# A change to a kernel

A Trainium2 kernel in raw Bass. Each change is traced through the code before it is run; then its result is given, and at the end why.

## The inputs

From the reference program:

~~~python
kernel_name = 'mk_flamingo_gated_d4_seqx_r4_754fd3'
~~~

The reference program's inputs, by name, type and shape:

~~~text
x: float32 [2, 1024, 256]
ctx_1024: float32 [2, 77, 256]
fside_BxSxS2_0: float32 [2, 1024, 77]
mask_Bx1xSxS2_ff0: float32 [2, 1, 1024, 77]
mask_Bx1x1xS2_ff0: float32 [2, 1, 1, 77]
mask_Bx1xSxS2_ik1: int32 [2, 1, 1024, 77]
g_xattn: float32 [4]
g_ffn: float32 [4]
L0_xattn_wq: float32 [256, 16, 64]
L0_xattn_wk: float32 [256, 16, 64]
L0_xattn_wv: float32 [256, 16, 64]
L0_xattn_wo: float32 [16, 64, 256]
L0_ffn_qweights: int32 [6, 256, 256]
L0_ffn_scales: float32 [6, 256, 16]
L0_ffn_biases: float32 [6, 256]
L0_ffn_lora_a: float32 [6, 32, 256]
L0_ffn_lora_b: float32 [6, 256, 32]
L0_ffn_ln_gamma: float32 [3, 256]
L0_ffn_ln_beta: float32 [3, 256]
L1_xattn_Wq: float32 [4, 256, 16, 64]
L1_xattn_Wk: float32 [4, 256, 16, 64]
L1_xattn_Wv: float32 [4, 256, 16, 64]
L1_xattn_Wo: float32 [4, 16, 64, 256]
L1_xattn_Wth: float32 [4, 1, 32]
L1_xattn_bth: float32 [4, 32]
L1_xattn_Wto: float32 [4, 32, 1]
L1_xattn_bto: float32 [4, 1]
L1_xattn_Wf1: float32 [4, 256, 1024]
L1_xattn_bf1: float32 [4, 1024]
L1_xattn_Wf2: float32 [4, 1024, 256]
L1_xattn_bf2: float32 [4, 256]
L1_ffn_gate_w: float32 [8, 256]
L1_ffn_gate_b: float32 [8]
L1_ffn_rms_w: float32 [8]
L1_ffn_w1: float32 [8, 256, 512]
L1_ffn_b1: float32 [8, 512]
L1_ffn_w2: float32 [8, 512, 256]
L1_ffn_b2: float32 [8, 256]
L2_xattn_Wv: float32 [16, 16]
L2_xattn_Wk: float32 [16, 16]
L2_xattn_Wq: float32 [16, 16]
L2_xattn_Wo: float32 [256, 256]
L2_xattn_bo: float32 [256]
L2_ffn_gate_w: float32 [256, 8]
L2_ffn_sh_gate: float32 [256, 512]
L2_ffn_sh_up: float32 [256, 512]
L2_ffn_sh_down: float32 [512, 256]
L2_ffn_rt_gate: float32 [8, 256, 512]
L2_ffn_rt_up: float32 [8, 256, 512]
L2_ffn_rt_down: float32 [8, 512, 256]
L3_xattn_Wq: float32 [256, 256]
L3_xattn_bq: float32 [256]
L3_xattn_Wk: float32 [256, 256]
L3_xattn_bk: float32 [256]
L3_xattn_Wv: float32 [256, 256]
L3_xattn_bv: float32 [256]
L3_xattn_Wo: float32 [256, 256]
L3_xattn_bo: float32 [256]
L3_ffn_g1: float32 [256]
L3_ffn_g2: float32 [256]
L3_ffn_w_down: float32 [256, 128]
L3_ffn_wq: float32 [128, 128]
L3_ffn_wk: float32 [128, 128]
L3_ffn_wv: float32 [128, 128]
L3_ffn_w_up: float32 [128, 256]
L3_ffn_router_w: float32 [256, 8]
L3_ffn_w1: float32 [8, 256, 512]
L3_ffn_w2: float32 [8, 512, 256]
L3_ffn_w3: float32 [8, 256, 512]
~~~

## The kernel

This version passes the check below. Parts that the changes do not touch are left out, as marked.

~~~python
from contextlib import ExitStack
import numpy as np
import concourse.bass as bass
from concourse import mybir
from concourse.alu_op_type import AluOpType as ALU
F32 = mybir.dt.float32
I32 = mybir.dt.int32
ACT = mybir.ActivationFunctionType
AX = mybir.AxisListType
P = 128
B, S, D = 2, 1024, 256
KD = D // P
TB = S // P
NT = B * TB
H, S2 = 16, 77
HK = H * S2
CH = -(-HK // P)
LASTROWS = HK - (CH - 1) * P
HE = H * 64
NTE = HE // P
PAIR = 2 * S2
VPAD = P + PAIR + P
CTX = B * S2
E, F = 8, 512
FC = F // P
GRP = 512
TG = GRP // P
NG = NT // TG
NEG = -1.0e30
BANK = 512
HD3 = 8
STOP = None
class Queue:
    def __init__(self, eng, sem, step=1):
        self.eng, self.sem, self.step, self.count, self.seen = eng, sem, step, 0, {}
    def wait(self, *marks):
        for mark in marks:
            if mark is None:
                continue
            queue, value = mark
            if self.seen.get(id(queue), 0) < value:
                self.eng.wait_ge(queue.sem, value)
                self.seen[id(queue)] = value
    def mark(self, ins):
        ins.then_inc(self.sem, self.step)
        self.count += self.step
        return (self, self.count)
    def last(self):
        return (self, self.count) if self.count else None
    def __call__(self, build, *after):
        self.wait(self.last(), *after)
        return self.mark(build(self.eng))
class Lane(Queue):
    def __init__(self, sem):
        super().__init__(None, sem, 16)
def program(nc, a, out):
    with ExitStack() as ctx:
        build(nc, ctx, a, out)
def build(nc, ctx, a, out):
    def sb(name, shape, dt=F32):
        return ctx.enter_context(nc.sbuf_tensor(name, shape, dt))
    def sem(name):
        return ctx.enter_context(nc.semaphore(name))
    def scratch(name, shape):
        return nc.dram_tensor(name, shape, F32, kind="Internal").ap()
    PE = Queue(nc.tensor, sem("pe_done"))
    V = Queue(nc.vector, sem("vector_done"))
    A = Queue(nc.scalar, sem("scalar_done"))
    G = Queue(nc.gpsimd, sem("gpsimd_done"))
    SP = Queue(nc.sync, sem("sync_unused"))
    dma_lanes = dma_a, dma_b, dma_c, dma_d, dma_e, dma_f = [Lane(sem(f"dma_{n}_landed")) for n in "abcdef"]
    lanes = [PE, V, A, G, *dma_lanes]
    def load(lane, dst, src, *after, columns=False):
        SP.wait(*after)
        return lane.mark(SP.eng.dma_start(dst, src, allow_slow_non_contiguous=columns))
    ahead = dma_f
    def fence(spare=None):
        for lane in dma_lanes:
            if lane is not spare:
                SP.wait(lane.last())
        for q in (PE, V, A, G):
            q.wait(q.last())
        nc.all_engine_barrier()
        for q in lanes:
            if q.count and q is not spare:
                nc.vector.sem_clear(q.sem)
        nc.all_engine_barrier()
        for q in lanes:
            if q is not spare:
                q.count = 0
        for q in (PE, V, A, G, SP):
            q.seen = {}
    x = sb("x", [P, NT, D])
    inner = sb("inner", [P, NT, D])
    Kt = sb("Kt", [P, B, KD, HK])
    Vt = sb("Vt", [P, B, CH, D])
    weights = sb("weights", [P, 4 * 2048])
    prep = sb("prep", [P, 2048 + NTE * B * PAIR + B * NTE * VPAD])
    shared = sb("shared", [P, 2 * HK + 2 * CH * P])
    prob = shared[:, 0:2 * HK].rearrange("p (n c) -> p n c", n=2)
# ... lines 101 to 103 left out
    ctxT = sb("ctxT", [P, KD, CTX])
    ident = sb("ident", [P, P])
    block = sb("block", [P, 8])
    ones = sb("ones", [P, P])
# ... lines 108 to 118 left out
    psum = ctx.enter_context(nc.psum_tensor("psum", [P, 8, BANK], F32))
    flat = psum[:, :, :].rearrange("p b c -> p (b c)")
    sT = inner[:, :, :].rearrange("p t d -> p (t d)").rearrange("p (k n) -> p k n", k=KD)
    def bcast(src, n):
        return src.rearrange("(o n) -> o n", o=1).to_broadcast([P, n])
    fside = sb("fside", [P, NT, S2])
    for bt in range(B):
# ... lines 126 to 148 left out
    fence()
    def statistics(src, inside=None, outside=None):
        for t in range(NT):
            V.wait(V.last())
            V.mark(nc.vector.bn_stats(bn6[:, t, :], src[:, t, :]))
        V.wait(V.last())
        for t in range(NT):
            V.mark(nc.vector.bn_aggr(meanvar[:, t, :], bn6[:, t, :]))
        reciprocal_root(meanvar[:, :, 1], inside, outside)
    def reciprocal_root(var, inside, outside):
        V(lambda e: e.tensor_scalar(rstd[:, :], var, inside or 0.0, None, ALU.add))
        r = A(lambda e: e.activation(rstd[:, :], rstd[:, :], ACT.Sqrt), V.last())
        V.wait(r)
        if outside:
            V(lambda e: e.tensor_scalar(rstd[:, :], rstd[:, :], outside, None, ALU.add))
        V(lambda e: e.reciprocal(rstd[:, :], rstd[:, :]))
    def normalise(dst, src, t, *after):
        return V(lambda e: e.tensor_scalar(dst, src[:, t, :], meanvar[:, t, 0:1], rstd[:, bass.ds(t, 1)],
                                           ALU.subtract, ALU.mult), *after)
    def turn(src, dst_psum, *after):
        PE.wait(*after)
        for k in range(KD):
            ins = nc.tensor.transpose(dst_psum[:, k * P:(k + 1) * P], src[:, k * P:(k + 1) * P],
                                      ident[:, :])
        return PE.mark(ins)
    class Ring:
        def __init__(self, banks):
            self.banks, self.free, self.n = banks, [None] * len(banks), -1
        def take(self):
            self.n = (self.n + 1) % len(self.banks)
            return self.banks[self.n], self.free[self.n]
        def give(self, mark):
            self.free[self.n] = mark
    WqT = prep[:, 0:2048].rearrange("p (t d) -> p t d", t=NTE)
# ... lines 183 to 185 left out
    def clear_expanded():
        half = prep.shape[1] // 2
        G(lambda e: e.memset(prep[:, 0:half], 0.0))
        V(lambda e: e.memset(prep[:, half:], 0.0))
        fence()
    def prepare_wide(wq, wk, wv, wo, filler):
# ... lines 192 to 198 left out
        lo = load(dma_d, Wo, wo)
        ring = Ring(list(range(8)))
        for w, landed, scale, dst in ((Wk, lk, 0.125, lambda t, i: kexp[64 * i:64 * i + 64, t, :, S2 * i:S2 * i + S2]),
                                      (Wv, lv, 1.0, lambda t, i: vexp[64 * i:64 * i + 64, :, t, P + S2 * i:P + S2 * i + S2])):
            for t in range(NTE):
                bank, free = ring.take()
                PE.wait(landed, free)
                for k in range(KD):
                    ins = nc.tensor.matmul(psum[:, bank, 0:CTX], w[:, k, t * P:(t + 1) * P], ctxT[:, k, :],
# ... lines 208 to 235 left out
        for bt in range(B):
            for c in range(0, CH, 2):
                bank, free = ring.take()
                PE.wait(lo, free)
                for i in range(2):
                    pairs = [t for t in range(NTE) if t * PAIR < (c + i + 1) * P and (t + 1) * PAIR > (c + i) * P]
# ... lines 242 to 252 left out
        ring = Ring([4, 5, 6, 7])
# ... lines 254 to 270 left out
        for bt in range(B):
# ... lines 272 to 281 left out
    WIDE = [[(n * BANK, min(BANK, HK - n * BANK), [(0, n * BANK), (1, n * BANK)])] for n in range(3)]
    HALF = 8 * S2
    NARROW = [[(0, BANK, [(0, 0)])],
              [(BANK, HALF - BANK, [(0, BANK)]), (HALF, 2 * BANK - HALF, [(1, 0)])],
              [(2 * BANK, HK - 2 * BANK, [(1, 2 * BANK - HALF)])]]
    def attention(stream, pieces, scale, biased, gate, project=None, out_bias=None):
        with nc.Fori(0, B) as bt:
            free_s = [None, None]
# ... lines 290 to 295 left out
            def normal(t):
                return normalise(xn[:, t % 2, :], stream, bt * TB + t, xn_read[t % 2])
            def turned(t, n):
                par = t % 2
                so = flat[:, (6 + par) * BANK:(6 + par) * BANK + D]
                tr = turn(xn[:, par, :], so, n, xt_read[par])
                xn_read[par] = tr
                cp = A(lambda e: e.copy(xnTt[:, par, :, :].rearrange("p k c -> p (k c)"), so), tr, lhs_read[par])
                if project is not None:
                    cp = project(par, so, cp)
                xt_read[par] = cp
                return cp
            def scores(t, cp):
                par = t % 2
                lhs = xnTt if project is None else qTt
                PE.wait(cp, free_s[par])
                for bank in pieces:
                    for at, cols, parts in bank:
                        for k, src in parts:
                            ins = nc.tensor.matmul(flat[:, par * 3 * BANK + at:par * 3 * BANK + at + cols],
                                                   lhs[:, par, k, :], Kt[:, bt, k, src:src + cols],
                                                   start=(k == parts[0][0]), stop=(k == parts[-1][0]))
                lhs_read[par] = PE.mark(ins)
                return lhs_read[par]
            def softmax(t, m):
# ... lines 321 to 333 left out
                return ex
            def share(t, ex):
                par = t % 2
                Pb = prob[:, par, :].rearrange("p (h c) -> p h c", h=H)
                total = row[:, par, H:2 * H]
                V(lambda e: e.tensor_reduce(total, Pb, AX.X, ALU.add), ex)
                V(lambda e: e.reciprocal(total, total))
                return V(lambda e: e.tensor_tensor(Pb, Pb, total.unsqueeze(2).to_broadcast([P, H, S2]), ALU.mult))
            def outputs(t, ready):
# ... lines 343 to 356 left out
                free_s[par] = cp
                PE.wait(cp, free_o[par])
                o = flat[:, (6 + par) * BANK + D:(6 + par) * BANK + 2 * D]
                for c in range(CH):
# ... lines 361 to 367 left out
            def residual(t, m):
                o = flat[:, (6 + t % 2) * BANK + D:(6 + t % 2) * BANK + 2 * D]
                tile = bt * TB + t
                free_o[t % 2] = V(lambda e: e.scalar_tensor_tensor(stream[:, tile, :], o, gate, stream[:, tile, :],
                                                                   ALU.mult, ALU.add), m)
# ... lines 373 to 389 left out
    def slot(s):
        w = weights[:, s * 3072:(s + 1) * 3072]
        return (w[:, 0:1024].rearrange("p (k f) -> p k f", k=KD), w[:, 1024:2048].rearrange("p (k f) -> p k f", k=KD),
                w[:, 2048:3072].rearrange("p (f d) -> p f d", f=FC))
# ... lines 394 to 396 left out
    def fresh_state():
        return {"ring": Ring([0, 1, 2, 3]), "hid": [None] * 4, "y": [None, None], "n": 0, "tmp": [None, None]}
    def experts(acc, slots, func, gated, xT, gate_of, state=None):
        state = state or fresh_state()
        hring = state["ring"]
        def first(s, landed, g, f):
            w1, w3, _ = slot(s)
            n = state["n"]
            state["n"] += 1
            outs = []
            for w in ((w1, w3) if gated else (w1,)):
                bank, free = hring.take()
                i = hring.n
                PE.wait(free, landed)
                for k in range(KD):
                    ins = nc.tensor.matmul(psum[:, bank, :], w[:, k, f * P:(f + 1) * P],
# ... lines 413 to 429 left out
        def second(s, g, f, n, ready):
            _, _, w2 = slot(s)
            y = flat[:, (4 + 2 * (g % 2)) * BANK:(6 + 2 * (g % 2)) * BANK]
            PE.wait(ready, state["y"][g % 2] if f == 0 else None)
            for t in range(TG):
                ins = nc.tensor.matmul(y[:, t * D:(t + 1) * D], hidden[:, n % 4, t * P:(t + 1) * P], w2[:, f, :],
# ... lines 436 to 445 left out
        for s, landed in slots:
# ... lines 447 to 452 left out
        second(*behind)
    def fetch_expert(lane, s, w1, w3, w2, b1, *after):
        to1, to3, to2 = slot(s)
        load(lane, to1, w1.rearrange("(k p) f -> p k f", p=P), *after)
        if w3 is not None:
            load(lane, to3, w3.rearrange("(k p) f -> p k f", p=P))
        if b1 is not None:
            load(lane, bias1[:, s, :], b1.rearrange("(f p) -> p f", p=P), columns=True)
        return load(lane, to2, w2.rearrange("(f p) d -> p f d", p=P))
    def expert_pairs(acc, fetch, func, gated, xT, gate_of):
        with nc.Fori(0, E // 2) as i:
            state = fresh_state()
            got1 = fetch(dma_b, 1, 2 * i + 1)
            experts(acc, [(0, None)], func, gated, xT, lambda s, tile: gate_of(2 * i, tile), state)
            fetch(dma_a, 0, (2 * i + 2) % E, PE.last(), A.last())
            experts(acc, [(1, got1)], func, gated, xT, lambda s, tile: gate_of(2 * i + 1, tile), state)
            fence()
    def feed_input(src, dst, per_tile=None, gain=None):
        with nc.Fori(0, B) as bt:
            xn_read = [None, None]
            read = [None, None]
            for t in range(TB):
# ... lines 475 to 479 left out
                xn_read[par] = tr
                A.wait(tr)
                if gain is None:
                    read[par] = A(lambda e: e.copy(dst[:, :, bass.ds(tile * P, P)],
# ... lines 484 to 495 left out
    def router(with_bias, gain=None):
        def work(tile, par, bank, after):
            A.wait(after)
            if gain is None:
                A(lambda e: e.copy(xnTt[:, par, :, :].rearrange("p k c -> p (k c)"), bank[:, 0:D]))
# ... lines 501 to 512 left out
    def over(v):
        return v.unsqueeze(2).to_broadcast([P, NT, E])
    def first_best(best, scores_, top, order):
        V(lambda e: e.tensor_reduce(top, scores_, AX.X, ALU.max))
        V(lambda e: e.tensor_tensor(best, scores_, over(top), ALU.is_equal))
        V(lambda e: e.tensor_tensor(best, best, order.unsqueeze(1).to_broadcast([P, NT, E]), ALU.mult))
        V(lambda e: e.tensor_reduce(rank[:, :], best, AX.X, ALU.max))
        V(lambda e: e.tensor_tensor(best, best, over(rank[:, :]), ALU.is_equal))
# ... lines 521 to 524 left out
    def descending():
        for e_ in range(E):
            G(lambda e: e.memset(order[:, e_:e_ + 1], float(E - e_)))
    def finish():
        o = None
        for bt in range(B):
            o = load(dma_a, out[bt].rearrange("(t p) d -> p t d", p=P), x[:, bt * TB:(bt + 1) * TB, :])
        SP.wait(o)
    def head64(ap):
        return ap.rearrange("(k p) n h -> p k (n h)", p=P)
    def begins(stage):
        return STOP is None or (STOP[1] < stage <= STOP[0])
# ... lines 537 to 544 left out
    def quantised_ffn():
        NL, R = 6, 32
        WT = weights[:, 0:NL * 2 * D].rearrange("p (j k o) -> p j k o", j=NL, k=KD)
# ... lines 548 to 569 left out
        ring = Ring([0, 1, 2, 3, 4, 5, 6, 7])
# ... lines 571 to 573 left out
        for n in range(2 * NL):
# ... lines 575 to 578 left out
            cp = A(lambda e: e.copy(lbT[:, i, :], psum[0:R, bank, 0:P]), m, lb_read[i])
            PE.wait(cp)
            lora = PE.mark(nc.tensor.matmul(psum[:, bank, D:2 * D], lbT[:, i, :], la[:, j, :], start=True, stop=True))
            lb_read[i] = lora
# ... lines 583 to 591 left out
        with nc.Fori(0, 3) as blk:
            turned_tile = [xnTt[:, 0], xnTt[:, 1], qTt[:, 0], qTt[:, 1]]
            for layer in range(2):
                ring = Ring([0, 1, 2, 3, 4, 5, 6, 7])
                lhs_read = [None] * 4
                waiting = []
                def product(t, bank, cp):
                    PE.wait(cp)
                    y = psum[:, bank, D:2 * D]
                    nc.tensor.matmul(y, ones[0:1, :], brow[:, 2 * blk + layer, :], start=True, stop=False)
# ... lines 602 to 612 left out
                for t in range(NT):
# ... lines 614 to 618 left out
                    else:
# ... lines 620 to 622 left out
                        for k in range(KD):
                            cp = A(lambda e: e.activation(turned_tile[t % 4][:, k, :], psum[:, bank, k * P:(k + 1) * P],
                                                          ACT.Gelu, bias=beta[:, bass.ds(blk, 1), k],
                                                          scale=gamma[:, bass.ds(blk, 1), k]), tr, lhs_read[t % 4])
                    waiting.append((t, bank, cp))
                    if len(waiting) > 2:
                        product(*waiting.pop(0))
# ... lines 630 to 640 left out
    def decoder():
        K = 32
# ... lines 643 to 653 left out
            def vector_of(name, n):
                return a[name][layer].rearrange("(o n) -> o n", o=1).to_broadcast([P, n])
# ... lines 656 to 668 left out
            def distance_step():
                if len(steps) == K:
                    return
                j = len(steps)
                steps.append(j)
                r = prob[:, j % 2, :]
                m = A(lambda e: e.activation(r, flat_side, ACT.Relu, scale=wth[:, j:j + 1], bias=bth[:, j:j + 1]),
                      got, used[j % 2])
                used[j % 2] = V(lambda e: e.scalar_tensor_tensor(flat_bias, r, wto[:, j:j + 1], flat_bias,
                                                                 ALU.mult, ALU.add), m)
# ... lines 679 to 703 left out
    def one_gate_experts():
        gw = small[0:E, 600:600 + D]
        b2 = small[0:E, 600:600 + D]
        def fetch(lane, s, e, *after):
            return fetch_expert(lane, s, a["L1_ffn_w1"][e], None, a["L1_ffn_w2"][e], a["L1_ffn_b1"][e], *after)
        fetch(ahead, 0, 0)
# ... lines 710 to 745 left out
    if begins(3):
        one_gate_experts()
    def block_diagonal(dst, lhs, rhs, bank, landed):
        PE.wait(landed)
        m = PE.mark(nc.tensor.matmul(psum[:, bank, 0:P], lhs, rhs, start=True, stop=True))
        b3 = block[:, :].unsqueeze(2).to_broadcast([P, 8, 16])
        V(lambda e: e.tensor_tensor(dst.rearrange("p (h c) -> p h c", h=8),
                                    psum[:, bank, 0:P].rearrange("p (h c) -> p h c", h=8), b3, ALU.mult), m)
    def shared_head_attention():
# ... lines 755 to 780 left out
        def projection(n):
            def of(dst, g):
                PE.wait(V.last())
                return PE.mark(nc.tensor.matmul(dst, bd[:, n, :], ctxT[:, g, :], start=True, stop=True))
            return of
# ... lines 786 to 790 left out
    def best_expert():
        def fetch(lane, s, e, *after):
            return fetch_expert(lane, s, a["L2_ffn_rt_gate"][e], a["L2_ffn_rt_up"][e], a["L2_ffn_rt_down"][e], None, *after)
        fetch(ahead, 0, 0)
# ... lines 795 to 808 left out
        feed_input(x, sT)
        experts(x, [(1, None)], ACT.Silu, True, lambda s: xnT, lambda s, tile: tanh_g[:, 6:7])
        fence()
        expert_pairs(x, fetch, ACT.Silu, True, lambda s: sT, lambda e, tile: gates[:, tile, bass.ds(e, 1)])
    if begins(5):
        best_expert()
    def biased_attention():
        w = [weights[:, n * KD * D:(n + 1) * KD * D].rearrange("p (k d) -> p k d", k=KD) for n in range(4)]
        kv_bias = weights[:, 2400:2404]
        bq = weights[:, 2404:2406]
        bo = weights[0:1, 2410:2410 + D]
        for n, name in enumerate(("Wq", "Wk", "Wv", "Wo")):
            got = load(dma_a, w[n], a["L3_xattn_" + name].rearrange("(k p) d -> p k d", p=P))
        for g in range(KD):
            for n, name in enumerate(("bk", "bv")):
                load(dma_b, kv_bias[:, 2 * g + n:2 * g + n + 1],
                     a["L3_xattn_" + name][g * P:(g + 1) * P].rearrange("(p o) -> p o", o=1), columns=True)
            load(dma_b, bq[:, g:g + 1], a["L3_xattn_bq"][g * P:(g + 1) * P].rearrange("(p o) -> p o", o=1), columns=True)
        got_b = load(dma_b, bo, a["L3_xattn_bo"].rearrange("(o d) -> o d", o=1))
        statistics(x, 1e-5)
        V.wait(got_b)
        def projection(n):
            def of(dst, g):
                PE.wait(got)
                for k in range(KD):
                    ins = nc.tensor.matmul(dst, w[n][:, k, g * P:(g + 1) * P], ctxT[:, k, :], start=(k == 0), stop=(k == KD - 1))
                return PE.mark(ins)
            return of
        prepare_narrow(projection(1), projection(2), w[3], got, kv_bias)
        fence()
        q_read = [None, None]
        def project(par, so, after):
            PE.wait(after)
            for g in range(KD):
                for k in range(KD):
                    ins = nc.tensor.matmul(so[:, g * P:(g + 1) * P], w[0][:, k, g * P:(g + 1) * P], xnTt[:, par, k, :],
                                           start=(k == 0), stop=(k == KD - 1))
            m = PE.mark(ins)
            for g in range(KD):
                r = A(lambda e: e.activation(qTt[:, par, g, :], so[:, g * P:(g + 1) * P], ACT.Identity,
                                             bias=bq[:, g:g + 1]), m)
            return r
        attention(x, NARROW, 0.25, False, tanh_g[:, 3:4], project=project, out_bias=bo)
    if begins(6):
        biased_attention()
    def latent_block():
        L = H * HD3
        EPS = 1e-5
        q_dram = scratch("q_heads", (B * H, HD3, S))
        k_dram = scratch("k_heads", (B * H, HD3, S))
        heads = weights[0:HD3 + 1, 0:4 * S].rearrange("p (n s c) -> p n s c", n=2, s=2)
        values = weights[:, 4096:4096 + NT * H * 9].rearrange("p (t h c) -> p t h c", t=NT, h=H)
        small_w = weights[:, 6400:8192]
        PT_COLS = sum(S - j * P for j in range(TB))
        expT = prep[:, 0:2 * PT_COLS].rearrange("p (n c) -> p n c", n=2)
        Kflat = Kt[:, :, :, :].rearrange("p b k c -> p (b k c)")
        cosT, sinT = Kflat[:, 0:S], Kflat[:, S:2 * S]
        causal = Kflat[:, 2 * S:3 * S]
        causalT = Kflat[:, 4 * S:4 * S + P]
        mrow = Kflat[0:TB, 3 * S + 256:3 * S + 256 + 2 * P].rearrange("p (n c) -> p n c", n=2)
        Vflat = Vt[:, :, :, :].rearrange("p b c d -> p (b c d)")
        qT, kT = Vflat[:, 0:NT * P], Vflat[:, NT * P:2 * NT * P]
        cT = Vflat[:, 2 * NT * P:2 * NT * P + 2 * GRP].rearrange("p (n c) -> p n c", n=2)
        wd = prep[:, 0:KD * L].rearrange("p (k l) -> p k l", k=KD)
        wqkv = prep[:, 256:256 + 5 * L].rearrange("p (n l) -> p n l", n=5)
        w_up = small_w[:, 0:D]
        gain = small_w[:, 256:260].rearrange("p (n k) -> p n k", n=2)
        rope = prep[:, 1024:1024 + 4 * GRP].rearrange("p (n c) -> p n c", n=4)
        junk = bias[:, :, :].rearrange("p t s -> p (t s)")[:, 0:S]
        attended = shared[:, 0:NT * L].rearrange("p (t l) -> p t l", t=NT)
        maxima = row[:, :, 0:TB]
        shares = row[:, :, 16:16 + TB]
        load(dma_a, cosT, a["rope_cos"])
        load(dma_a, sinT, a["rope_sin"])
        load(dma_b, wd, a["L3_ffn_w_down"].rearrange("(k p) l -> p k l", p=P))
        for n, name in enumerate(("wq", "wk", "wv")):
            load(dma_b, wqkv[:, n, :], a["L3_ffn_" + name])
        load(dma_b, w_up, a["L3_ffn_w_up"])
        for n, name in enumerate(("g1", "g2")):
            got = load(dma_b, gain[:, n, :], a["L3_ffn_" + name].rearrange("(k p) -> p k", p=P), columns=True)
        load(dma_c, w_gate, a["L3_ffn_router_w"].rearrange("(k p) e -> p k e", p=P))
        descending()
        G(lambda e: e.memset(causal, 0.0))
        G(lambda e: e.affine_select(out=causal[:, S - P:S], in_=causal[:, S - P:S], compare_op=ALU.is_ge, fill=NEG,
                                    base=0, pattern=[[-1, P]], channel_multiplier=1))
        G(lambda e: e.memset(causalT, 0.0))
        G(lambda e: e.affine_select(out=causalT, in_=causalT, compare_op=ALU.is_ge, fill=NEG, base=0,
                                    pattern=[[1, P]], channel_multiplier=-1))
        G(lambda e: e.memset(values[:, :, :, :].rearrange("p t h c -> p (t h c)"), 1.0))
        G(lambda e: e.memset(heads[:, :, :, :].rearrange("p n s c -> p (n s c)"), 1.0))
        statistics(x, 1e-5)
        for t in range(NT):
            normalise(inner[:, t, :], x, t)
        def mean_square_statistics():
            statistics(inner, EPS)
            sq = top_a[:, :]
            V(lambda e: e.tensor_tensor(sq, meanvar[:, :, 0], meanvar[:, :, 0], ALU.mult))
            V(lambda e: e.tensor_tensor(meanvar[:, :, 1], meanvar[:, :, 1], sq, ALU.add))
            reciprocal_root(meanvar[:, :, 1], EPS, None)
            V(lambda e: e.memset(meanvar[:, :, 0], 0.0))
        mean_square_statistics()
        for n in range(2):
            w = wqkv[:, n, :].rearrange("p (j two) -> p j two", two=2)
            sw = wqkv[:, 3 + n, :].rearrange("p (j two) -> p j two", two=2)
            V(lambda e: e.tensor_scalar(sw[:, :, 0], w[:, :, 1], -1.0, None, ALU.mult), got)
            V(lambda e: e.tensor_scalar(sw[:, :, 1], w[:, :, 0], 1.0, None, ALU.mult))
        fence()
        feed_input(inner, xnT, gain=gain[:, 0, :])
        cT_read = None
        for g in range(NG):
            par = g % 2
            for k in range(KD):
                ins = nc.tensor.matmul(psum[:, 0, :], wd[:, k, :], xnT[:, k, g * GRP:(g + 1) * GRP],
                                       start=(k == 0), stop=(k == KD - 1))
            cp = A(lambda e: e.copy(cT[:, par, :], psum[:, 0, :]), PE.mark(ins))
            PE.wait(cp, cT_read)
            for n, w in enumerate((0, 3, 1, 4)):
                m = PE.mark(nc.tensor.matmul(psum[:, 1 + n, :], wqkv[:, w, :], cT[:, par, :], start=True, stop=True))
            for t in range(TG):
                mv = PE.mark(nc.tensor.matmul(psum[:, 5, t * P:(t + 1) * P], cT[:, par, t * P:(t + 1) * P],
                                              wqkv[:, 2, :], start=True, stop=True))
            at = (g * GRP) % S
            for n, dst in ((0, qT), (2, kT)):
                V(lambda e: e.tensor_tensor(rope[:, n, :], psum[:, 1 + n, :], cosT[:, at:at + GRP], ALU.mult), m)
                V(lambda e: e.tensor_tensor(rope[:, n + 1, :], psum[:, 2 + n, :], sinT[:, at:at + GRP], ALU.mult))
                V(lambda e: e.tensor_tensor(dst[:, g * GRP:(g + 1) * GRP], rope[:, n, :], rope[:, n + 1, :], ALU.add))
            cT_read = A(lambda e: e.copy(values[:, g * TG:(g + 1) * TG, :, 0:HD3],
                                         psum[:, 5, :].rearrange("p (t h c) -> p t h c", t=TG, h=H)), mv)
            PE.wait(V.last(), cT_read)
        for n, (src, dst) in enumerate(((qT, q_dram), (kT, k_dram))):
            for bt in range(B):
                load(dma_a, dst[bt * H:(bt + 1) * H].rearrange("h c s -> (h c) s"), src[:, bt * S:(bt + 1) * S], V.last())
        fence()
        def fetch_head(lane, slot_, index, *after):
            load(lane, heads[0:HD3, 0, slot_, :], q_dram[index], *after)
            return load(lane, heads[0:HD3, 1, slot_, :], k_dram[index])
        for s in range(2):
            fetch_head(dma_a, s, s)
        fence()
        start = [sum(S - i * P for i in range(j)) for j in range(TB)]
        with nc.Fori(0, B * H // 2) as i:
            free = [None, None]
            n = 0
            def score_maxima(s):
                nonlocal n
                for t in range(TB):
                    cols = (t + 1) * P
                    base = (n % 2) * 2 * BANK
                    PE.wait(free[n % 2])
                    for at in range(0, cols, BANK):
                        w = min(BANK, cols - at)
                        ins = nc.tensor.matmul(flat[:, base + at:base + at + w], heads[0:HD3, 0, s, t * P:(t + 1) * P],
                                               heads[0:HD3, 1, s, at:at + w], start=True, stop=True)
                    m = PE.mark(ins)
                    free[n % 2] = V(lambda e: e.tensor_tensor_reduce(
                        junk[:, 0:cols], flat[:, base:base + cols], causal[:, S - cols:S], 1.0, -3.0e38,
                        ALU.add, ALU.max, maxima[:, s, t:t + 1]), m)
                    n += 1
                return V.last()
            def maxima_row(s, m):
                PE.wait(m, A.last())
                tr = PE.mark(nc.tensor.transpose(psum[0:TB, 7, s * P:(s + 1) * P], maxima[:, s, :], ident[:, :]))
                cp = A(lambda e: e.mul(mrow[:, s, :], psum[0:TB, 7, s * P:(s + 1) * P], -1.0), tr)
                return load((dma_c, dma_d)[s], heads[HD3:HD3 + 1, 0, s, :], mrow[:, s, :], cp)
            ring = Ring([4, 5, 6])
            def exponentials(s, landed):
                for j in range(TB):
                    for at in range(j * P, S, BANK):
                        w = min(BANK, S - at)
                        bank, fr = ring.take()
                        PE.wait(landed, fr)
                        m = PE.mark(nc.tensor.matmul(psum[:, bank, 0:w], heads[:, 1, s, j * P:(j + 1) * P],
                                                     heads[:, 0, s, at:at + w], start=True, stop=True))
                        to = start[j] + at - j * P
                        if at == j * P:
                            m = V(lambda e: e.tensor_tensor(psum[:, bank, 0:P], psum[:, bank, 0:P], causalT, ALU.add), m)
                        ex = A(lambda e: e.activation(expT[:, s, to:to + w], psum[:, bank, 0:w], ACT.Exp,
                                                      scale=float(HD3) ** -0.5), m)
                        ring.give(ex)
                return PE.last()
            def weigh(s):
                PE.wait(A.last(), free[0], free[1])
                o = psum[:, 2 * s, 0:TB * 9].rearrange("p (t c) -> p t c", c=9)
                for t in range(TB):
                    for j in range(t + 1):
                        at = start[j] + (t - j) * P
                        ins = nc.tensor.matmul(o[:, t, :], expT[:, s, at:at + P],
                                               values[:, (i // 8) * TB + j, (2 * i + s) % H, :],
                                               start=(j == 0), stop=(j == t))
                m = PE.mark(ins)
                V(lambda e: e.reciprocal(shares[:, s, :], o[:, :, HD3]), m)
                dst = attended.rearrange("p (b t) (h c) -> p b t h c", b=B, h=H)[:, i // 8, :, (2 * i + s) % H, :]
                V(lambda e: e.tensor_tensor(dst, o[:, :, 0:HD3], shares[:, s, :].unsqueeze(2).to_broadcast([P, TB, HD3]),
                                            ALU.mult))
            m0 = score_maxima(0)
            m1 = score_maxima(1)
            r0 = maxima_row(0, m0)
            r1 = maxima_row(1, m1)
            for s, r in ((0, r0), (1, r1)):
                read = exponentials(s, r)
                fetch_head((dma_a, dma_b)[s], s, (2 * i + 2 + s) % (B * H), read)
            weigh(0)
            weigh(1)
            fence()
        oT_read, free = [None, None], [None, None]
        for t in range(NT):
            par = t % 2
            bank = psum[:, par, :]
            PE.wait(free[par])
            tr = PE.mark(nc.tensor.transpose(bank[:, 0:P], attended[:, t, :], ident[:, :]))
            cp = A(lambda e: e.copy(xnTt[:, par, 0, :], bank[:, 0:P]), tr, oT_read[par])
            PE.wait(cp)
            m = PE.mark(nc.tensor.matmul(bank[:, D:2 * D], xnTt[:, par, 0, :], w_up, start=True, stop=True))
            oT_read[par] = m
            free[par] = V(lambda e: e.tensor_tensor(inner[:, t, :], bank[:, D:2 * D], inner[:, t, :], ALU.add), m)
        mean_square_statistics()
        gain2 = small[:, 600:602]
        V(lambda e: e.tensor_copy(gain2, gain[:, 1, :]))
        fence()
        def fetch(lane, s, e, *after):
            return fetch_expert(lane, s, a["L3_ffn_w1"][e], a["L3_ffn_w3"][e], a["L3_ffn_w2"][e], None, *after)
        fetch(ahead, 0, 0)
        feed_input(inner, xnT, router(False, gain2), gain=gain2)
        p, first_, second_, left = (wide[:, n] for n in range(4))
        V(lambda e: e.tensor_reduce(top_a[:, :], logits[:, :, :], AX.X, ALU.max))
        V(lambda e: e.tensor_tensor(p, logits[:, :, :], over(top_a[:, :]), ALU.subtract))
        A(lambda e: e.activation(p, p, ACT.Exp), V.last())
        V.wait(A.last())
        first_best(first_, p, top_a[:, :], order[:, :])
        V(lambda e: e.scalar_tensor_tensor(left, first_, -2.0, p, ALU.mult, ALU.add))
        first_best(second_, left, top_b[:, :], order[:, :])
        V(lambda e: e.tensor_tensor(first_, first_, second_, ALU.add))
        V(lambda e: e.tensor_tensor(top_a[:, :], top_a[:, :], top_b[:, :], ALU.add))
        V(lambda e: e.reciprocal(top_a[:, :], top_a[:, :]))
        V(lambda e: e.tensor_tensor(p, p, over(top_a[:, :]), ALU.mult))
        V(lambda e: e.tensor_tensor(p, p, first_, ALU.mult))
# ... lines 1045 to 1047 left out
        fence()
        expert_pairs(x, fetch, ACT.Silu, True, lambda s: xnT, lambda e, tile: gates[:, tile, bass.ds(e, 1)])
    if begins(7):
        latent_block()
    finish()
_TYPES = {"f": F32, "i": I32}
def rotation_tables():
    freq = np.float32(1.0) / np.float32(10000.0) ** (np.arange(0, HD3, 2, dtype=np.float32) / np.float32(HD3))
    angle = freq[:, None] * np.arange(S, dtype=np.float32)[None, :]
    rows = np.tile(np.repeat(angle, 2, axis=0), (H, 1))
    return np.cos(rows).astype(np.float32), np.sin(rows).astype(np.float32)
def kernel(**inputs):
    import concourse.bacc as bacc
# ... lines 1061 to 1063 left out
    for name, value in inputs.items():
        v = np.ascontiguousarray(value)
        arrays["in_" + name] = v
        aps[name] = nc.dram_tensor("in_" + name, v.shape, _TYPES[v.dtype.kind], kind="ExternalInput").ap()
    for name, table in zip(("rope_cos", "rope_sin"), rotation_tables()):
        arrays["in_" + name] = table
        aps[name] = nc.dram_tensor("in_" + name, table.shape, F32, kind="ExternalInput").ap()
    out = nc.dram_tensor("out_0", (B, S, D), F32, kind="ExternalOutput").ap()
# ... lines 1072 to 1075 left out
~~~

## The check

Each version is built for the chip and then run in the instruction-level simulator with its race detector on. The run must end, and the outputs must be finite and agree with the reference within bounds. A version can fail by a data race, a semaphore race, a deadlock, NaN or inf, wrong values, a read of memory that it has not written, or a refusal by the build. The simulator fills memory that was never written with NaN and refuses most reads of bytes that still belong to an earlier tile. The race detector takes semaphore waits and drains, with what follows from them, as order. Queue order serves between TensorE's matmuls and transposes, except in the row-tile case below; on another engine it does not order a compute instruction's write after an earlier compute instruction's read, whatever the distance. It also counts as data races, when nothing orders them, two engines on one PSUM bank and 32-partition quadrant, reads included; two matmuls from different row tiles of one tiling mode into one bank and quadrant; and two Pool instructions in which different Q7 cores both read or both write the same 16 partitions, the cores being counted from each operand's start partition. A wait on an engine's compute instruction covers its earlier compute instructions. Most reads of SBUF or PSUM bytes last written under another tensor's name are refused, padding included.

## Change 1, to the kernel above

~~~diff
--- before.py
+++ after.py
@@ -5,6 +5,7 @@
 from concourse.alu_op_type import AluOpType as ALU
 F32 = mybir.dt.float32
 I32 = mybir.dt.int32
+BF16 = mybir.dt.bfloat16
 ACT = mybir.ActivationFunctionType
 AX = mybir.AxisListType
 P = 128
@@ -61,14 +62,15 @@
         return ctx.enter_context(nc.sbuf_tensor(name, shape, dt))
     def sem(name):
         return ctx.enter_context(nc.semaphore(name))
-    def scratch(name, shape):
-        return nc.dram_tensor(name, shape, F32, kind="Internal").ap()
+    def scratch(name, shape, dt=F32):
+        return nc.dram_tensor(name, shape, dt, kind="Internal").ap()
     PE = Queue(nc.tensor, sem("pe_done"))
     V = Queue(nc.vector, sem("vector_done"))
     A = Queue(nc.scalar, sem("scalar_done"))
     G = Queue(nc.gpsimd, sem("gpsimd_done"))
     SP = Queue(nc.sync, sem("sync_unused"))
-    dma_lanes = dma_a, dma_b, dma_c, dma_d, dma_e, dma_f = [Lane(sem(f"dma_{n}_landed")) for n in "abcdef"]
+    dma_lanes = [Lane(sem(f"dma_{n}_landed")) for n in "abcdefghij"]
+    dma_a, dma_b, dma_c, dma_d, dma_e, dma_f, *more_lanes = dma_lanes
     lanes = [PE, V, A, G, *dma_lanes]
     def load(lane, dst, src, *after, columns=False):
         SP.wait(*after)
@@ -854,19 +856,27 @@
     def latent_block():
         L = H * HD3
         EPS = 1e-5
-        q_dram = scratch("q_heads", (B * H, HD3, S))
-        k_dram = scratch("k_heads", (B * H, HD3, S))
-        heads = weights[0:HD3 + 1, 0:4 * S].rearrange("p (n s c) -> p n s c", n=2, s=2)
+        PARTS = 3
+        STACK = PARTS * PARTS * HD3
+        ROWS = STACK + PARTS
+        SLOTS, TURN = 4, 8
+        q_dram = scratch("q_heads", (B * H, PARTS, HD3, S), BF16)
+        qk_parts = scratch("qk_parts", (2, PARTS, B * H, HD3, S), BF16)
+        k_dram = scratch("k_heads", (B * H, PARTS, PARTS, HD3, S), BF16)
+        heads = weights[0:ROWS, 0:SLOTS * S].bitcast(BF16).rearrange("p (n s c) -> p n s c", n=2, s=SLOTS)
         values = weights[:, 4096:4096 + NT * H * 9].rearrange("p (t h c) -> p t h c", t=NT, h=H)
         small_w = weights[:, 6400:8192]
         PT_COLS = sum(S - j * P for j in range(TB))
         expT = prep[:, 0:2 * PT_COLS].rearrange("p (n c) -> p n c", n=2)
         Kflat = Kt[:, :, :, :].rearrange("p b k c -> p (b k c)")
+        Vflat = Vt[:, :, :, :].rearrange("p b c d -> p (b c d)")
         cosT, sinT = Kflat[:, 0:S], Kflat[:, S:2 * S]
         causal = Kflat[:, 2 * S:3 * S]
         causalT = Kflat[:, 4 * S:4 * S + P]
-        mrow = Kflat[0:TB, 3 * S + 256:3 * S + 256 + 2 * P].rearrange("p (n c) -> p n c", n=2)
-        Vflat = Vt[:, :, :, :].rearrange("p b c d -> p (b c d)")
+        mrow = Kflat[0:TB, 3 * S:3 * S + 2 * P].rearrange("p (n c) -> p n c", n=2)
+        mparts = Kflat[0:TB, 3 * S + 2 * P:3 * S + 5 * P].bitcast(BF16).rearrange("p (n a c) -> p n a c", n=2, a=PARTS)
+        head_values = Kflat[:, 4 * S + P:4 * S + P + 2 * TB * 9].rearrange("p (n t c) -> p n t c", n=2, c=9)
+        sums = Vflat[0:9, 0:2 * S].rearrange("p (n c) -> p n c", n=2)
         qT, kT = Vflat[:, 0:NT * P], Vflat[:, NT * P:2 * NT * P]
         cT = Vflat[:, 2 * NT * P:2 * NT * P + 2 * GRP].rearrange("p (n c) -> p n c", n=2)
         wd = prep[:, 0:KD * L].rearrange("p (k l) -> p k l", k=KD)
@@ -874,6 +884,7 @@
         w_up = small_w[:, 0:D]
         gain = small_w[:, 256:260].rearrange("p (n k) -> p n k", n=2)
         rope = prep[:, 1024:1024 + 4 * GRP].rearrange("p (n c) -> p n c", n=4)
+        split = prep[:, 3072:3072 + 2 * PARTS * S].bitcast(BF16).rearrange("p (n a c) -> p n a c", n=2, a=PARTS)
         junk = bias[:, :, :].rearrange("p t s -> p (t s)")[:, 0:S]
         attended = shared[:, 0:NT * L].rearrange("p (t l) -> p t l", t=NT)
         maxima = row[:, :, 0:TB]
@@ -895,7 +906,7 @@
         G(lambda e: e.affine_select(out=causalT, in_=causalT, compare_op=ALU.is_ge, fill=NEG, base=0,
                                     pattern=[[1, P]], channel_multiplier=-1))
         G(lambda e: e.memset(values[:, :, :, :].rearrange("p t h c -> p (t h c)"), 1.0))
-        G(lambda e: e.memset(heads[:, :, :, :].rearrange("p n s c -> p (n s c)"), 1.0))
+        G(lambda e: e.memset(heads[:, 1, :, :].rearrange("p s c -> p (s c)"), 1.0))
         statistics(x, 1e-5)
         for t in range(NT):
             normalise(inner[:, t, :], x, t)
@@ -935,80 +946,139 @@
             cT_read = A(lambda e: e.copy(values[:, g * TG:(g + 1) * TG, :, 0:HD3],
                                          psum[:, 5, :].rearrange("p (t h c) -> p t h c", t=TG, h=H)), mv)
             PE.wait(V.last(), cT_read)
-        for n, (src, dst) in enumerate(((qT, q_dram), (kT, k_dram))):
-            for bt in range(B):
-                load(dma_a, dst[bt * H:(bt + 1) * H].rearrange("h c s -> (h c) s"), src[:, bt * S:(bt + 1) * S], V.last())
-        fence()
-        def fetch_head(lane, slot_, index, *after):
-            load(lane, heads[0:HD3, 0, slot_, :], q_dram[index], *after)
-            return load(lane, heads[0:HD3, 1, slot_, :], k_dram[index])
+        for n, src in enumerate((qT, kT)):
+            for a_ in range(PARTS):
+                part = A(lambda e: e.copy(split[:, n, a_, :], src), V.last())
+                if a_ < PARTS - 1:
+                    V(lambda e: e.tensor_tensor(src, src, split[:, n, a_, :], ALU.subtract), part)
+            for a_ in range(PARTS):
+                for bt in range(B):
+                    stored = load(dma_a, qk_parts[n, a_, bt * H:(bt + 1) * H].rearrange("h c s -> (h c) s"),
+                                  split[:, n, a_, bt * S:(bt + 1) * S], part)
+        by_head = [qk_parts[n].rearrange("a h c s -> h a (c s)") for n in range(2)]
+        load(dma_b, q_dram.rearrange("h a c s -> h a (c s)"), by_head[0], stored)
+        for b_ in range(PARTS):
+            load(dma_b, k_dram[:, :, b_].rearrange("h a c s -> h a (c s)"), by_head[1])
+        fence()
+        def fetch_head(slot_, index, *after):
+            lane = more_lanes[slot_]
+            load(lane, heads[0:STACK, 1, slot_, :], k_dram[index].rearrange("a b c s -> (a b c) s"), *after)
+            for a_ in range(PARTS):
+                got_ = load(lane, heads[a_ * PARTS * HD3:(a_ + 1) * PARTS * HD3, 0, slot_, :],
+                            q_dram[index].rearrange("b c s -> (b c) s"))
+            return got_
         for s in range(2):
-            fetch_head(dma_a, s, s)
+            fetch_head(s, s)
         fence()
         start = [sum(S - i * P for i in range(j)) for j in range(TB)]
-        with nc.Fori(0, B * H // 2) as i:
+        with nc.Fori(0, B * H // TURN) as i:
             free = [None, None]
-            n = 0
-            def score_maxima(s):
-                nonlocal n
+            ring = Ring([4, 5])
+            landed = {0: None, 1: None}
+            values_read, sums_read, exp_read, out_free = [None, None], [None, None], [None, None], None
+            state = {"n": 0, "out_free": None}
+            def score_maximum(h, t):
+                s, n = h % SLOTS, state["n"]
+                state["n"] += 1
+                cols, base = (t + 1) * P, (n % 2) * 2 * BANK
+                PE.wait(free[n % 2], landed[h])
+                for at in range(0, cols, BANK):
+                    w = min(BANK, cols - at)
+                    ins = nc.tensor.matmul(flat[:, base + at:base + at + w], heads[0:STACK, 0, s, t * P:(t + 1) * P],
+                                           heads[0:STACK, 1, s, at:at + w], start=True, stop=True)
+                m = PE.mark(ins)
+                free[n % 2] = V(lambda e: e.tensor_tensor_reduce(
+                    junk[:, 0:cols], flat[:, base:base + cols], causal[:, S - cols:S], 1.0, -3.0e38,
+                    ALU.add, ALU.max, maxima[:, h % 2, t:t + 1]), m)
+            def maxima_rows(h):
+                bank, fr = ring.take()
+                PE.wait(V.last(), fr)
+                tr = PE.mark(nc.tensor.transpose(psum[0:TB, bank, 0:P], maxima[:, h % 2, :], ident[:, :]))
+                left = mrow[:, h % 2, :]
+                r = A(lambda e: e.mul(left, psum[0:TB, bank, 0:P], -1.0), tr)
+                ring.give(r)
+                for a_ in range(PARTS):
+                    r = A(lambda e: e.copy(mparts[:, h % 2, a_, :], left), V.last())
+                    if a_ < PARTS - 1:
+                        V(lambda e: e.tensor_tensor(left, left, mparts[:, h % 2, a_, :], ALU.subtract), r)
+                for a_ in range(PARTS):
+                    got_ = load((dma_c, dma_d)[h % 2], heads[STACK + a_:STACK + a_ + 1, 0, h % SLOTS, :],
+                                mparts[:, h % 2, a_, :], r)
+                return got_
+            def exponentials(h, j, rows_landed):
+                s = h % SLOTS
+                for at in range(j * P, S, BANK):
+                    w = min(BANK, S - at)
+                    bank, fr = ring.take()
+                    PE.wait(rows_landed, fr)
+                    m = PE.mark(nc.tensor.matmul(psum[:, bank, 0:w], heads[:, 1, s, j * P:(j + 1) * P],
+                                                 heads[:, 0, s, at:at + w], start=True, stop=True))
+                    to = start[j] + at - j * P
+                    if at == j * P:
+                        m = V(lambda e: e.tensor_tensor(psum[:, bank, 0:P], psum[:, bank, 0:P], causalT, ALU.add), m)
+                    ring.give(A(lambda e: e.activation(expT[:, h % 2, to:to + w], psum[:, bank, 0:w], ACT.Exp,
+                                                       scale=float(HD3) ** -0.5), m, exp_read[h % 2]))
+            def weigh(h, keys, done_exp):
+                p_ = h % 2
+                PE.wait(done_exp, vals[p_])
+                if keys[0] == 0:
+                    PE.wait(sums_read[0])
+                for j in keys:
+                    for lo, hi in ((0, BANK), (BANK, S)):
+                        lo = max(lo, j * P)
+                        if lo < hi:
+                            ins = nc.tensor.matmul(flat[0:9, 6 * BANK + lo:6 * BANK + hi], head_values[:, p_, j, :],
+                                                   expT[:, p_, start[j] + lo - j * P:start[j] + hi - j * P],
+                                                   start=(j == 0), stop=(j == TB - 1 or (hi == BANK and j == 3)))
+                return PE.mark(ins)
+            def divide(h, m):
+                p_ = h % 2
+                cp = A(lambda e: e.copy(sums[:, p_, :], flat[0:9, 6 * BANK:8 * BANK]), m, sums_read[1])
+                sums_read[0] = cp
+                bank, fr = ring.take()
+                PE.wait(cp, fr)
+                o = psum[:, bank, 0:TB * 9].rearrange("p (t c) -> p t c", c=9)
                 for t in range(TB):
-                    cols = (t + 1) * P
-                    base = (n % 2) * 2 * BANK
-                    PE.wait(free[n % 2])
-                    for at in range(0, cols, BANK):
-                        w = min(BANK, cols - at)
-                        ins = nc.tensor.matmul(flat[:, base + at:base + at + w], heads[0:HD3, 0, s, t * P:(t + 1) * P],
-                                               heads[0:HD3, 1, s, at:at + w], start=True, stop=True)
-                    m = PE.mark(ins)
-                    free[n % 2] = V(lambda e: e.tensor_tensor_reduce(
-                        junk[:, 0:cols], flat[:, base:base + cols], causal[:, S - cols:S], 1.0, -3.0e38,
-                        ALU.add, ALU.max, maxima[:, s, t:t + 1]), m)
-                    n += 1
-                return V.last()
-            def maxima_row(s, m):
-                PE.wait(m, A.last())
-                tr = PE.mark(nc.tensor.transpose(psum[0:TB, 7, s * P:(s + 1) * P], maxima[:, s, :], ident[:, :]))
-                cp = A(lambda e: e.mul(mrow[:, s, :], psum[0:TB, 7, s * P:(s + 1) * P], -1.0), tr)
-                return load((dma_c, dma_d)[s], heads[HD3:HD3 + 1, 0, s, :], mrow[:, s, :], cp)
-            ring = Ring([4, 5, 6])
-            def exponentials(s, landed):
+                    ins = nc.tensor.transpose(o[:, t, :], sums[:, p_, t * P:(t + 1) * P], ident[0:9, 0:9])
+                m = PE.mark(ins)
+                sums_read[1] = m
+                V(lambda e: e.reciprocal(shares[:, p_, :], o[:, :, HD3]), m)
+                dst = attended.rearrange("p (b t) (h c) -> p b t h c", b=B, h=H)[:, i // (H // TURN), :,
+                                                                                 (i * TURN + h) % H, :]
+                ring.give(V(lambda e: e.tensor_tensor(dst, o[:, :, 0:HD3],
+                                                      shares[:, p_, :].unsqueeze(2).to_broadcast([P, TB, HD3]), ALU.mult)))
+            vals = [None, None]
+            def take_values(h):
+                vals[h % 2] = G(lambda e: e.tensor_copy(
+                    head_values[:, h % 2, :, :],
+                    values.rearrange("p (b t) h c -> p b t h c", b=B)[:, i // (H // TURN), :, (i * TURN + h) % H, :]),
+                    values_read[h % 2])
+            for t in range(TB):
+                score_maximum(0, t)
+            rows = {0: maxima_rows(0)}
+            done_exp = {}
+            for h in range(TURN + 1):
+                if h < TURN:
+                    if h + 2 < TURN:
+                        landed[h + 2] = fetch_head((h + 2) % SLOTS, i * TURN + h + 2, PE.last())
+                    else:
+                        fetch_head((h + 2) % SLOTS, (i * TURN + h + 2) % (B * H), PE.last())
+                    take_values(h)
                 for j in range(TB):
-                    for at in range(j * P, S, BANK):
-                        w = min(BANK, S - at)
-                        bank, fr = ring.take()
-                        PE.wait(landed, fr)
-                        m = PE.mark(nc.tensor.matmul(psum[:, bank, 0:w], heads[:, 1, s, j * P:(j + 1) * P],
-                                                     heads[:, 0, s, at:at + w], start=True, stop=True))
-                        to = start[j] + at - j * P
-                        if at == j * P:
-                            m = V(lambda e: e.tensor_tensor(psum[:, bank, 0:P], psum[:, bank, 0:P], causalT, ALU.add), m)
-                        ex = A(lambda e: e.activation(expT[:, s, to:to + w], psum[:, bank, 0:w], ACT.Exp,
-                                                      scale=float(HD3) ** -0.5), m)
-                        ring.give(ex)
-                return PE.last()
-            def weigh(s):
-                PE.wait(A.last(), free[0], free[1])
-                o = psum[:, 2 * s, 0:TB * 9].rearrange("p (t c) -> p t c", c=9)
-                for t in range(TB):
-                    for j in range(t + 1):
-                        at = start[j] + (t - j) * P
-                        ins = nc.tensor.matmul(o[:, t, :], expT[:, s, at:at + P],
-                                               values[:, (i // 8) * TB + j, (2 * i + s) % H, :],
-                                               start=(j == 0), stop=(j == t))
-                m = PE.mark(ins)
-                V(lambda e: e.reciprocal(shares[:, s, :], o[:, :, HD3]), m)
-                dst = attended.rearrange("p (b t) (h c) -> p b t h c", b=B, h=H)[:, i // 8, :, (2 * i + s) % H, :]
-                V(lambda e: e.tensor_tensor(dst, o[:, :, 0:HD3], shares[:, s, :].unsqueeze(2).to_broadcast([P, TB, HD3]),
-                                            ALU.mult))
-            m0 = score_maxima(0)
-            m1 = score_maxima(1)
-            r0 = maxima_row(0, m0)
-            r1 = maxima_row(1, m1)
-            for s, r in ((0, r0), (1, r1)):
-                read = exponentials(s, r)
-                fetch_head((dma_a, dma_b)[s], s, (2 * i + 2 + s) % (B * H), read)
-            weigh(0)
-            weigh(1)
+                    if h < TURN:
+                        exponentials(h, j, rows[h])
+                    if h + 1 < TURN:
+                        score_maximum(h + 1, j)
+                    if h >= 1 and j % 2 == 0 and j < 6:
+                        weigh(h - 1, (j // 2,), done_exp[h - 1])
+                if h + 1 < TURN:
+                    rows[h + 1] = maxima_rows(h + 1)
+                if h < TURN:
+                    done_exp[h] = A.last()
+                if h >= 1:
+                    m = weigh(h - 1, (3, 4, 5, 6, 7), done_exp[h - 1])
+                    exp_read[(h - 1) % 2] = values_read[(h - 1) % 2] = m
+                    divide(h - 1, m)
             fence()
         oT_read, free = [None, None], [None, None]
         for t in range(NT):
~~~

### Trace

1. The hunks, in order.
 - Header: `BF16`, and a dtype argument for `scratch`.
 - Lanes: ten DMA semaphores "a".."j"; `more_lanes` holds g, h, i, j.
 - Layout: `heads` becomes bf16 with 75 rows and 4 slots. New: `qk_parts`, `mparts`, `head_values`, `sums`, `split`. `mrow` moves, and `Vflat` is defined earlier.
 - Memset: only the key half of `heads` is set to 1.0.
 - Store: q and k are split into three bf16 parts, stored, then restacked in DRAM. `fetch_head` loads 72 rows.
 - Loop: 4 trips of 8 heads, software pipelined. Banks 0-3 hold scores, ring 4 and 5, sums 6 and 7.

2. Do the views fit? STACK = 3·3·8 = 72, ROWS = 75. `weights[0:ROWS, 0:SLOTS * S]` is 4096 fp32, so 8192 bf16 = 2·4·1024. `values` starts at 4096 and takes 16·16·9 = 2304, ending at 6400, where `small_w` starts. `prep` is 2048 + 2464 + 6560 = 11072 wide, and `split` covers 3072 to 9216: 6144 fp32, or 12288 bf16 = 2·3·2048. `rope` ends at 3072. They fit.

3. `Kt` has 2·2·1232 = 4928 columns. `causal` is 2048-3072, `mrow` 3072-3328, `mparts` 3328-3712 (768 bf16 = 2·3·128), `causalT` 4096-4224, `head_values` 4224-4368. None overlap. `sums` lies over the old `qT`, whose last reader is the split before a `fence()`. `expT` (9216 columns) overlaps `split`; the fence waits on dma_a, which read it.

4. Split loop. `A.copy(split[n,a], src)` waits `V.last()`; the subtraction waits `part`; the next copy waits that subtraction. Stores wait the last `part`, and A's earlier copies precede it. Is the DRAM restack ordered? `stored` is the final dma_a mark, the total of all 12 stores, so the wait needs every store to land. The later dma_b copies follow that wait on SP. The fence then waits dma_b before `fetch_head` reads.

5. Stack algebra. Key row (a,b,c) holds part a of k, since `k_dram[:, :, b_]` repeats over b. Query row (a,b,c) holds part b of q, since `q_dram[index]` is loaded at each `a_*24`. The sum over 72 rows gives all nine products. Rows 72-74 are ones against the three parts of the negative maximum. The key ones come from the memset; fetches touch only 0:72. Query rows 72-74 are first read in `exponentials`, after `rows_landed`. No unwritten byte is read.

6. Slot reuse over the trip. h=0 fetches head 2 into slot 2; h=2 fetches head 4 into slot 0; h=6 fetches the next trip's head 0 into slot 0, last read by head 4; h=7 does slot 1, last read by head 5. Each waits `PE.last()`, which covers `exponentials` of head h-2. `score_maximum(h+1, ...)` waits `landed[h+1]`, fetched one step earlier. Heads 0 and 1 rely on the preceding fence, inside or before the loop.

7. Can two increments meet one wait on a lane? Lane i carries head 2 (to 64) and head 6 (to 128). Head 6 is issued at h=4 after `PE.last()`, while PE waited for 64 at h=1. On dma_c, head 0's rows reach 48; head 2's rows are issued after A's copies, which follow exponentials that depended on that wait. The order is closed.

8. `mparts` parity reuse: `maxima_rows(h + 2)` writes on A while head h's row DMA might still be reading? PE waited for `rows[h]`, and A then waited for those matmuls before its exponentials, all before `maxima_rows(h + 2)`. `mrow` is rewritten after `tr`, which waited `V.last()`, so the earlier subtractions are done. `maxima` of one parity is rewritten by V after a PE mark behind the transpose that read it.

9. PSUM. Scores use 0-1 or 2-3 by n, each behind `free[n % 2]`. Each ring user takes once and gives before the next take, so `give` marks the right bank. In `exponentials` V adds, then A reads, then PE reuses after A. `divide` gives the bank after V's last read. Its 9-row transposes may be another row tiling from the 75-row matmuls, but `PE.wait(cp, fr)` puts a completed reader between.

10. Accumulation in 6 and 7. Key 0 starts both banks over all 512 columns; keys 1-3 add to 128+, 256+, 384+ of bank 6, and keys 1-7 to bank 7. For j ≥ 4 the first piece has lo = hi = 512 and is skipped. Key order is 0, 1, 2 (at j = 0, 2, 4), then 3-7. As the Trainium skill's PSUM page puts it, a start clears a whole bank's bits in its quadrants; no other group uses these banks. A restart at key 0 waits `sums_read[0]`, the copy out.

11. `expT` parity: A waits `exp_read[h % 2]`, set by the final `weigh` of head h-2, one step earlier. `weigh(h-1)` waits `done_exp[h-1]`, the last A mark of that step. `take_values(h)` waits `values_read[h % 2]` likewise; `weigh` waits `vals`. `sums` is copied after `sums_read[1]`. All closed.

12. Output. `sums` row 8 is the denominator, since column 8 of `values` stays 1.0. Transposing [9,128] with `ident[0:9, 0:9]` gives [128,9], matching `o[:, t, :]`. Head 8i+h belongs to batch i//2, head (8i+h)%16, as indexed.

13. Legality and deadlock. GpSimd touches only SBUF in `take_values`. PE operands are bf16 with bf16, or fp32 with fp32. Row DMAs move bf16 to bf16, so no cast on SP; the [8,128] to [1,1024] form matches the removed load. Each wait names an already emitted mark, so no cycle forms. More runtime indices per trip need more registers on SP, V and G; the printed lines show no limit.

14. `row`'s definition and some of `feed_input` and `router` are left out. `maxima` and `shares` keep their old slices, and `xnT` is filled again after the loop.

15. Weighing: no fault was found. The riskiest new access is the slot refill by `fetch_head` beside running exponentials, closed by its `PE.last()` wait and the four-slot rotation. The remaining doubt is builder treatment of bitcast views and runtime indices. The forecast is a pass.

Verdict before the run: it passes the check (chance of passing: 83 in 100).

### Result

The version passed the check.

## Why change 1 passed

A near version was refused by the build:

~~~text
AssertionError: Cannot rearrange SBTensorHandle or PSumTensorHandle across different partitions
  line 1140, in kernel: program(nc, aps, out)
  line 59, in program: build(nc, ctx, a, out)
  line 1119, in build: latent_block()
  line 957, in latent_block: stored = load(dma_a, to, split[:, a_, bt * S:(bt + 1) * S].rearrange("(h c) s -> h c s", h=H), part)
~~~

From that version to this one (the hunks that bear on the fault; one other is left out):

~~~diff
--- before.py
+++ after.py
@@ -862,4 +862,5 @@
         SLOTS, TURN = 4, 8
         q_dram = scratch("q_heads", (B * H, PARTS, HD3, S), BF16)
+        qk_parts = scratch("qk_parts", (2, PARTS, B * H, HD3, S), BF16)
         k_dram = scratch("k_heads", (B * H, PARTS, PARTS, HD3, S), BF16)
         heads = weights[0:ROWS, 0:SLOTS * S].bitcast(BF16).rearrange("p (n s c) -> p n s c", n=2, s=SLOTS)
@@ -946,16 +947,17 @@
                                          psum[:, 5, :].rearrange("p (t h c) -> p t h c", t=TG, h=H)), mv)
             PE.wait(V.last(), cT_read)
-        for src, dst in ((qT, q_dram), (kT, k_dram)):
+        for n, src in enumerate((qT, kT)):
             for a_ in range(PARTS):
-                part = A(lambda e: e.copy(split[:, a_, :], src), V.last())
+                part = A(lambda e: e.copy(split[:, n, a_, :], src), V.last())
                 if a_ < PARTS - 1:
-                    V(lambda e: e.tensor_tensor(src, src, split[:, a_, :], ALU.subtract), part)
+                    V(lambda e: e.tensor_tensor(src, src, split[:, n, a_, :], ALU.subtract), part)
             for a_ in range(PARTS):
                 for bt in range(B):
-                    for to in ([dst[bt * H:(bt + 1) * H, a_]] if dst is q_dram else
-                               [dst[bt * H:(bt + 1) * H, a_, b_] for b_ in range(PARTS)]):
-                        stored = load(dma_a, to, split[:, a_, bt * S:(bt + 1) * S].rearrange("(h c) s -> h c s", h=H), part)
-            A.wait(stored)
-            SP.wait(stored)
+                    stored = load(dma_a, qk_parts[n, a_, bt * H:(bt + 1) * H].rearrange("h c s -> (h c) s"),
+                                  split[:, n, a_, bt * S:(bt + 1) * S], part)
+        by_head = [qk_parts[n].rearrange("a h c s -> h a (c s)") for n in range(2)]
+        load(dma_b, q_dram.rearrange("h a c s -> h a (c s)"), by_head[0], stored)
+        for b_ in range(PARTS):
+            load(dma_b, k_dram[:, :, b_].rearrange("h a c s -> h a (c s)"), by_head[1])
         fence()
         def fetch_head(slot_, index, *after):
~~~

The likeliest place to break was the store that turns 128 SBUF partitions into 16 heads of 8 rows. The near version did the split on the SBUF side, `split[:, a_, bt * S:(bt + 1) * S].rearrange("(h c) s -> h c s", h=H)`, and the build refused it: "Cannot rearrange SBTensorHandle or PSumTensorHandle across different partitions". The deciding rule comes from that message.

In this version the SBUF operand stays a plain `[128, S]` slice, `split[:, n, a_, bt * S:(bt + 1) * S]`. Heads and rows are merged on the DRAM side: `qk_parts[n, a_, bt * H:(bt + 1) * H].rearrange("h c s -> (h c) s")`. Because `qk_parts` keeps the part index outside the heads, the 16 × 8 rows are contiguous there. Copies from DRAM to DRAM, through `by_head`, then build `q_dram` and `k_dram`. The first waits `stored`, the mark of all 12 stores, and the later ones follow it on the same issuing engine.

The Trainium skill's DMA page says that a DMA pattern whose later dimension steps partitions builds, runs and mis-addresses, and advises blocking on the DRAM side. Here the builder refused the view earlier, so the two differ about the build.

On a chip. No chip run of this version is shown, and a pass in the simulator leaves that open.

The trace in hindsight. The forecast was right. Step 4 comes nearest, since it follows the stores and the restack in DRAM. It tests only their order, though, and no step asks whether the store's SBUF view splits the partition axis, which is what the near version got wrong.

Step 10 is false in "For j ≥ 4 the first piece has lo = hi = 512". That holds for j = 4; for j = 5, 6 and 7, `lo = max(lo, j * P)` gives 640, 768 and 896. The piece is still skipped by `if lo < hi`, so the conclusion stands. Step 11 is false in "the last A mark of that step": in steps 1 to 7, `divide` issues one more copy on A after `done_exp[h] = A.last()`. That mark still follows every exponential of its head, so the wait suffices.

The pass settles step 15's doubt about bitcast views and runtime indices, and step 13's about registers, for this build. Step 14 rested on left-out lines.

To carry over. When a change reshapes a tensor for a DMA between SBUF and DRAM, check on which side the partition axis is split or merged: keep the SBUF operand's partitions in dim 0 and do the blocking on the DRAM view.
